# A change to a kernel

A Trainium2 kernel in raw Bass. Each change is traced through the code before it is run; then its result is given, and at the end why.

## The inputs

From the reference program:

~~~python
kernel_name = 'mk_macaron_d2_jaxref_r8_7416b0'
~~~

The reference program's inputs, by name, type and shape:

~~~text
L0_attn_x: float32 [4, 1024, 128]
L0_attn_Wq: float32 [128, 128]
L0_attn_bq: float32 [128]
L0_attn_Wk: float32 [128, 128]
L0_attn_bk: float32 [128]
L0_attn_Wv: float32 [128, 128]
L0_attn_bv: float32 [128]
L0_attn_Wo: float32 [128, 128]
L0_attn_bo: float32 [128]
L0_attn_projection: float32 [16, 32, 8]
L0_ffn_expert_sel: float32 [32, 128]
L0_ffn_keys: float32 [32, 128, 64]
L0_ffn_values: float32 [32, 64, 128]
L1_attn_P_q: float32 [16, 128, 64]
L1_attn_P_k: float32 [16, 128, 64]
L1_attn_P_v: float32 [16, 128, 64]
L1_attn_P_o: float32 [16, 128, 64]
L1_ffn_Wg: float32 [128, 8]
L1_ffn_W1: float32 [8, 128, 512]
L1_ffn_b1: float32 [8, 512]
L1_ffn_W2: float32 [8, 512, 128]
L1_ffn_b2: float32 [8, 128]
~~~

## The kernel

This version passes the check below. Parts that the changes do not touch are left out, as marked.

~~~python
from contextlib import ExitStack
from dataclasses import dataclass
from typing import Callable
import concourse.bass as bass
from concourse import mybir
F32 = mybir.dt.float32
F32R = mybir.dt.float32r
BF16 = mybir.dt.bfloat16
I32 = mybir.dt.int32
U32 = mybir.dt.uint32
ALU = mybir.AluOpType
ACT = mybir.ActivationFunctionType
# ... lines 13 to 17 left out
BT = 4
BLK = BT * P
NB = T // BLK
# ... lines 21 to 73 left out
def build(nc, I, out):
# ... lines 75 to 109 left out
    before = sb("before", [P, P], BF16)
    onesb = sb("onesb", [P, P], BF16)
# ... lines 112 to 130 left out
    mv = sb("mv", [P, BT, 2], F32)
    var, rs, rt = (sb(n, [P, BT], F32) for n in ("var", "rs", "rt"))
# ... lines 133 to 136 left out
    def bank(k):
        return psum[:, k, :]
# ... lines 139 to 154 left out
    def ln_step(e, i, k, step, xn_ready, nt=BT):
        xn = ed[:].rearrange("p k t d -> p (k t) d")
        v, y, z = var[:, 0:nt], rs[:, 0:nt], rt[:, 0:nt]
        if k > 0:
            e.wait_ge(step, (LN_STEPS - 1) * i + k)
# ... lines 160 to 163 left out
        elif k == 1:
            apart(e, spare_v)
            for t in range(nt):
                last = e.bn_aggr(mv[:, t, :], st[:, t, :])
        elif k == 2:
            last = e.tensor_scalar(v, mv[:, 0:nt, 1], LN_EPS, None, ALU.add)
# ... lines 170 to 173 left out
        elif k == LN_STEPS - 1:
            for t in range(nt):
                last = e.tensor_scalar(xn[:, t, :], x[:, bass.ds(i * nt + t, 1), :].rearrange("p a d -> p (a d)"),
                                       mv[:, t, 0:1], rs[:, t:t + 1], ALU.subtract, ALU.mult)
# ... lines 178 to 183 left out
        last.then_inc(xn_ready if k == LN_STEPS - 1 else step, 1)
# ... lines 185 to 197 left out
    def deviations(dve, then, some=slice(0, NT)):
# ... lines 199 to 202 left out
        for _ in range(3):
# ... lines 204 to 222 left out
    def split_pe(pe, S, beside=None):
# ... lines 224 to 280 left out
    def setup():
# ... lines 282 to 287 left out
        names = ("measured", "step", "set", "xn_ready", "xT_done", "xT_out", "xh_done", "filled", "logit_done", "gate_in", "max_done",
                 "top_set", "rest_set", "gate_set", "rest_done", "folds_out", "raw_read")
        S = {n: sem("op_" + n) for n in names}
# ... lines 291 to 323 left out
        def gpsimd(pool):
# ... lines 325 to 338 left out
            then(pool.memset(before[:], 1.0))
            select(before[:], [[1, P]], 0, -1, ALU.is_gt, 0.0)
            pool.memset(onesb[:], 1.0)
# ... lines 342 to 373 left out
            def rest_of(k, part, parts):
                hi, lo, w = weights[k]
                pool.wait_ge(cast, k + 1)
                step = w.shape[1] // parts
                some = slice(part * step, (part + 1) * step)
# ... lines 379 to 500 left out
                if i == 6:
                    round_weights(2, w_load, NLOAD)
                if i == 7:
                    little_ones()
            for k in range(4):
                fold(k)
        def choose(dve, k, parts=(0, 1, 2)):
            if 0 in parts:
                dve.wait_ge(S["gate_in"], k + 1)
            choose_gates(dve, k, S, gtok[k % ROOMS], left, parts)
        def late_dve(dve, i, j):
            if CHOSEN + i < NB and j in (6, 8, 10):
                choose(dve, CHOSEN + i, (j // 2 - 3,))
        def vector(dve):
            n = 0
            def then(ins):
                nonlocal n
                n += 1
                ins.then_inc(S["step"], 1)
                dve.wait_ge(S["step"], n)
            def roots(h):
                some = slice(h * NT // 2, (h + 1) * NT // 2)
                deviations(dve, then, some)
                dve.tensor_copy(kept_rs[:, some], y_all[:, some])
                dve.scalar_tensor_tensor(kept_nb[:, some], aggr[:, some, 0], -1.0, y_all[:, some], ALU.mult, ALU.mult
                                         ).then_inc(S["set"], 1)
            dve.memset(spare_v[:], 0.0).then_inc(zeroed, 1)
            dve.wait_ge(zeroed, 1)
            for a in range(ROOMS):
                last = dve.memset(gtok[a][:, :, E0:], FILL)
            last.then_inc(S["filled"], 1)
            dve.wait_ge(S["filled"], 1)
            for i in range(NB):
                dve.wait_ge(x_load[i * XL // NB], 16)
                measure(dve, i, S["measured"])
                if i % HALF:
                    gather(dve, i - 1, S["measured"])
                if i % HALF == HALF - 1:
                    then(gather(dve, i, S["measured"]))
                    roots(i // HALF)
            for k in range(CHOSEN):
                choose(dve, k)
            dve.wait_ge(tr_done, 1)
            dve.wait_ge(a_hi, 1)
            dve.tensor_tensor(wg_centred[:], rawG[:], bank(B_M)[:, BLK // 2:BLK // 2 + E1], ALU.subtract)
        return Stage(S, tensor, scalar, vector, gpsimd, sync), late_dve
    top8 = sb("top8", [P, BT, 8], F32)
    GW = E0 + 8 - TOP0
    ROOMS, CHOSEN = 3, 5
    FILL = -1.0
    def product3(pe, dst, wh, wl, i, start=True, stop=True):
        pe.matmul(dst, wh, xl[:, blk(i)], start=start, stop=False)
        pe.matmul(dst, wl, xh[:, blk(i)], start=False, stop=False)
        return pe.matmul(dst, wh, xh[:, blk(i)], start=False, stop=stop)
    def wait_past(e, semaphore, count):
        if not isinstance(count, int) or count > 0:
            e.wait_ge(semaphore, count)
    def choice_rooms():
        some = row[:].rearrange("p s c w -> p (s c w)")
        rooms = [some[:, a * BT * GW:(a + 1) * BT * GW].rearrange("p (t e) -> p t e", t=BT) for a in range(ROOMS + 1)]
        return rooms[:ROOMS], rooms[ROOMS]
    def choose_gates(dve, k, S, gtok, left, parts=(0, 1, 2)):
        if 0 in parts:
            apart(dve, spare_v)
            for t in range(BT):
                last = dve.max(top8[:, t, :], gtok[:, t, 0:E0])
            last.then_inc(S["max_done"], 1)
        if 1 in parts:
            dve.wait_ge(S["max_done"], k + 1)
            dve.memset(top8[:, :, TOP0:], FILL).then_inc(S["top_set"], 1)
            dve.wait_ge(S["top_set"], k + 1)
            apart(dve, spare_v)
            for t in range(BT):
                last = dve.match_replace(left[:, t, :], top8[:, t, :], gtok[:, t, :], 0.0)
            last.then_inc(S["rest_set"], 1)
        if 2 in parts:
            dve.wait_ge(S["rest_set"], k + 1)
            dve.tensor_tensor(gate[:, blk(k, BT), :], gtok[:, :, 0:E0], left[:, :, 0:E0], ALU.subtract).then_inc(S["gate_set"], 1)
    m16 = sb("m16", [P, 2 * E1, NT], BF16)
    eq, rest = (sb(n, [P, BT, E1], F32) for n in ("eq", "rest"))
    most, top_at = sb("most", [P, BT], F32), sb("top_at", [P, BT], F32)
    run, place = sb("run", [P, (E1 + 1) * 2 * BT], F32), sb("place", [P, E1, 2 * BT], F32)
    taken, shift = sb("taken", [P, E1], F32), sb("shift", [P, E1], F32)
    row_sum, row_no = sb("row_sum", [P, 2, BT], F32), sb("row_no", [P, 2, 2, BT], I32)
    row_at = sb("row_at", [P, SPARSE + 2], I32)
    CHOOSE, COUNT_AT = 19, 11
    PLACES = CHOOSE - COUNT_AT
    RAW_AT = 2 * P
    N = NT * E1
    L, G = (own[:, k, :].rearrange("p (t e) -> p t e", t=NT) for k in range(2))
    before_all, upto, pos = later[:, 0:1], later[:, 1:1 + 2 * N], later[:, 0:2 * N]
    pos2 = pos.rearrange("p (e t) -> p e t", t=NT)
    pos4 = pos2.rearrange("p (c e) t -> p c e t", c=2)
    base = pos2[:, :, 0]
    ends = later[:, 0:(2 * E1 + 1) * NT].rearrange("p (e t) -> p e t", t=NT)[:, :, 0]
    A = later[:, 4 * N:5 * N].rearrange("p (t e) -> p t e", t=NT)
    tmp = later[:, 6 * N:8 * N].rearrange("p (c e t) -> p c e t", c=2, e=E1)
    adj, both, sums, s1, s2 = (later[:, 8 * N + a:8 * N + a + w] for a, w in ((0, 2 * E1), (16, 2 * E1), (32, 2 * NT), (96, NT),
                                                                             (128, NT)))
    sums = sums.rearrange("p (c t) -> p c t", c=2)
    near = hg[:, 1, 0:32 * E1].rearrange("p (b e) -> p b e", e=E1)
    blocks, last_of, shifted, found, first_of = (
        hg[:, 1, 32 * E1 + a:32 * E1 + a + w] for a, w in ((0, E1), (16, E1), (32, 32), (64, 32), (96, 32)))
    def choose_step(dve, i, k, S, found):
        four = blk(i, BT)
        if k < COUNT_AT:
            step = S["pick_step"]
            wait_past(dve, step, COUNT_AT * i + k)
        else:
            step = S["place_step"]
            wait_past(dve, step, PLACES * i + k - COUNT_AT)
        if k == 0:
            dve.wait_ge(S["logit_done"], i + 1)
        if k == COUNT_AT:
            dve.wait_ge(S["counted"], i + 1)
        if k == CHOOSE - 2 and i >= 2:
            dve.wait_ge(S["sent"][i % 2], 16 * 2 * BT * (i // 2))
        def wide(v):
            return v[:].unsqueeze(2).to_broadcast([P, BT, E1])
        raw = found[:, RAW_AT:RAW_AT + BT * E1].rearrange("p (t e) -> p t e", t=BT)
        below = L[:, four, :]
        back8 = iota8[:].unsqueeze(1).to_broadcast([P, BT, E1])
        m1, m2 = (m16[:, c * E1:(c + 1) * E1, four].rearrange("p e t -> p t e") for c in range(2))
        before_e, behind_e = (run[:].rearrange("p (e k) -> p e k", e=E1 + 1)[:, a:a + E1, 0] for a in range(2))
        if k == 0:
            last = dve.tensor_reduce(most[:], raw, AX.X, ALU.max)
        elif k == 1:
            last = dve.tensor_tensor(below, raw, wide(most), ALU.subtract)
        elif k == 2:
            last = dve.scalar_tensor_tensor(eq[:], below, 0.0, back8, ALU.is_equal, ALU.mult)
        elif k in (3, 9):
            last = dve.tensor_reduce(top_at[:], eq[:], AX.X, ALU.min)
        elif k in (4, 10):
            last = dve.tensor_tensor(m1 if k == 4 else m2, back8, wide(top_at), ALU.is_equal)
        elif k == 5:
            last = dve.scalar_tensor_tensor(rest[:], m1, -3e38, below, ALU.mult, ALU.add)
        elif k == 6:
            last = dve.tensor_reduce(most[:], rest[:], AX.X, ALU.max)
        elif k == 7:
            last = dve.tensor_tensor(eq[:], rest[:], wide(most), ALU.is_equal)
        elif k == 8:
            last = dve.tensor_tensor(eq[:], eq[:], back8, ALU.mult)
        elif k == 11:
            last = dve.tensor_tensor_scan(run[:, 1:1 + 2 * E1 * BT], onesb[:, 0:1].to_broadcast([P, 2 * E1 * BT]),
                                          found[:, 2 * E1 * BT:4 * E1 * BT], 0.0, ALU.mult, ALU.add)
        elif k == 12:
            last = dve.tensor_tensor(shift[:], taken[:], before_e, ALU.subtract)
        elif k == 13:
            last = dve.tensor_tensor(place[:].rearrange("p e k -> p (e k)"), run[:, 0:2 * E1 * BT], found[:, 0:2 * E1 * BT],
                                     ALU.add)
        elif k == 14:
            last = dve.tensor_tensor(place[:], place[:], shift[:].unsqueeze(2).to_broadcast([P, E1, 2 * BT]), ALU.add)
        elif k == 15:
            v = place[:].rearrange("p e (c t) -> p e c t", c=2)
            last = dve.tensor_tensor(v, v, m16[:, :, four].rearrange("p (c e) t -> p e c t", c=2), ALU.mult)
        elif k == 16:
            last = dve.tensor_reduce(row_sum[:], place[:].rearrange("p e (c t) -> p c t e", c=2), AX.X, ALU.add)
        elif k == 17:
            last = dve.tensor_copy(row_no[:, i % 2], row_sum[:])
        else:
            last = dve.tensor_tensor(taken[:], shift[:], behind_e, ALU.add)
        last.then_inc(step, 1)
    def row_of(i):
        return row[:] if i % 2 else row_even
    def wait_sent(e, S, i):
        if i >= 2:
            e.wait_ge(S["sent"][i % 2], 16 * 2 * BT * (i // 2))
    def fill_row(act, i, t, S):
        if t == 0:
            act.wait_ge(S["scaled"], i + 1)
            wait_sent(act, S, i)
        at = i * BT + t
        last = act.activation(row_of(i)[:, t, :, 0:P], x[:, at:at + 1, :].to_broadcast([P, 2, P]), ACT.Identity,
                              bias=kept_nb[:, at:at + 1], scale=kept_rs[:, at:at + 1])
        last.then_inc(S["filled"], 1)
    def tag_rows(dve, i, S):
        wait_sent(dve, S, i)
        dve.tensor_copy(row_of(i)[:, :, :, P:].bitcast(I32), answer[:, :, blk(i, BT)].rearrange("p c t -> p t c").unsqueeze(3)
                        ).then_inc(S["tagged"], 1)
    def send_rows(pool, i, S, paced):
        if i >= 1:
            pool.wait_ge(S["spaced"], i)
        pool.wait_ge(S["place_step"], PLACES * i + PLACES - 1)
        pool.wait_ge(S["filled"], BT * (i + 1))
        pool.wait_ge(S["tagged"], i + 1)
        apart(pool, spare_p).then_inc(S["spaced"], 1)
        for t in range(BT):
            for c in range(2):
                if t or c:
# ... lines 690 to 695 stand in the diff
            pe.matmul(bank(k), m[:], m16[:].rearrange("p e t -> p (e t)"), start=True, stop=True).then_inc(S["all_counted"], 1)
    def experts(dve, S):
        n = 0
        def then(ins):
            nonlocal n
            n += 1
            ins.then_inc(S["end_step"], 1)
            dve.wait_ge(S["end_step"], n)
        dve.wait_ge(S["place_step"], PLACES * NB)
        then(dve.scalar_tensor_tensor(blocks, iota[:, 0:E1], -float(REGION), taken[:], ALU.mult, ALU.add))
        then(dve.tensor_scalar(whole[:], blocks, float(BLK - 1), None, ALU.add))
        then(dve.tensor_scalar(whole[:], whole[:], BLK.bit_length() - 1, None, ALU.logical_shift_right))
        then(dve.tensor_copy(blocks, whole[:]))
        then(dve.tensor_tensor_scan(last_of, onesb[:, 0:1].to_broadcast([P, E1]), blocks, 0.0, ALU.mult, ALU.add))
        then(dve.tensor_scalar(shifted, iota[:], -1.0, None, ALU.add))
        then(dve.tensor_tensor(near, shifted.unsqueeze(2).to_broadcast([P, 32, E1]),
                               last_of.unsqueeze(1).to_broadcast([P, 32, E1]), ALU.is_ge))
        then(dve.tensor_reduce(found, near, AX.X, ALU.add))
        then(dve.tensor_tensor(near, near, blocks.unsqueeze(1).to_broadcast([P, 32, E1]), ALU.mult))
        then(dve.tensor_reduce(first_of, near, AX.X, ALU.add))
        then(dve.tensor_tensor(first_of, shifted, first_of, ALU.subtract))
        then(dve.tensor_scalar(first_of, first_of, float(BLK), None, ALU.mult))
        then(dve.scalar_tensor_tensor(first_of, found, float(E1), first_of, ALU.is_lt, ALU.mult))
        then(dve.scalar_tensor_tensor(first_of, found, float(REGION), first_of, ALU.mult, ALU.add))
        then(dve.tensor_scalar(found, found, float(E1 - 1), None, ALU.min))
        dve.tensor_copy(row_at[:], first_of[:, 0:SPARSE + 2])
        dve.tensor_copy(expert_of[:], found[:, 0:SPARSE + 2]).then_inc(S["listed"], 1)
    def positions(dve, S):
        n = 0
        def then(ins):
            nonlocal n
            n += 1
            ins.then_inc(S["pos_step"], 1)
            dve.wait_ge(S["pos_step"], n)
        dve.wait_ge(S["g_done"], NB)
        dve.memset(before_all, 0.0)
        dve.wait_ge(S["all_counted"], 2)
        then(dve.tensor_tensor_scan(upto, onesb[:, 0:1].to_broadcast([P, NT * 2 * E1]), bank(3), 0.0, ALU.mult, ALU.add))
        then(dve.tensor_tensor(both, ends[:, 1:], ends[:, 0:2 * E1], ALU.subtract))
        then(dve.tensor_scalar(adj[:, 0:E1], base[:, 0:E1], -1.0, None, ALU.mult))
        then(dve.tensor_tensor(adj[:, E1:], both[:, 0:E1], base[:, E1:], ALU.subtract))
        dve.tensor_tensor(pos, pos, bank(2), ALU.add).then_inc(S["sorted"], 1)
    def answer_weights(dve, S):
        n = 0
        def then(ins):
            nonlocal n
            n += 1
            ins.then_inc(S["weight_step"], 1)
            dve.wait_ge(S["weight_step"], n)
        def wide(v):
            return v.unsqueeze(2).to_broadcast([P, NT, E1])
        M1, M2 = (m16[:, k * E1:(k + 1) * E1, :].rearrange("p e t -> p t e") for k in range(2))
        then(dve.tensor_tensor(pos2, pos2, adj[:].unsqueeze(2).to_broadcast([P, 2 * E1, NT]), ALU.add))
        then(dve.tensor_reduce(s1, G, AX.X, ALU.add))
        then(dve.reciprocal(s2, s1))
        then(dve.tensor_tensor(G, G, wide(s2), ALU.mult))
        then(dve.tensor_tensor(A, M1, M2, ALU.add))
        then(dve.tensor_tensor(A, A, G, ALU.mult))
        then(dve.tensor_reduce(s1, A, AX.X, ALU.add))
        then(dve.tensor_scalar(s1, s1, GATE_EPS, None, ALU.add))
        then(dve.reciprocal(s2, s1))
        then(dve.tensor_tensor(G, G, wide(s2), ALU.mult))
        then(dve.scalar_tensor_tensor(pos, pos, float(CAP), m16[:].rearrange("p e t -> p (e t)"), ALU.is_lt, ALU.mult))
        for c in range(2):
            then(dve.tensor_tensor(tmp[:, c], pos4[:, c], G.rearrange("p t e -> p e t"), ALU.mult))
        then(dve.tensor_reduce(sums, tmp.rearrange("p c e t -> p c t e"), AX.X, ALU.add))
        dve.tensor_scalar(weight2[:], sums, 0.5, None, ALU.mult).then_inc(S["weighted"], 1)
    def blank_rows(sp, blanked):
        with sp.Fori(0, ROWS // BLK) as k:
            sp.dma_start(rows[blk(k), :].rearrange("(t p) w -> p t w", p=P),
                         blank[:].unsqueeze(1).to_broadcast([P, BT, ROW])).then_inc(blanked, 16)
        sp.wait_ge(blanked, 16 * (ROWS // BLK))
    PAIRS = H1 // 2
    B_O = (4, 7)
    def heads_sems():
# ... lines 771 to 831 left out
    def gated(ph, ahead, choose_late, nf, up, dn, scale):
        names = ["up_done", "g_done", "g_copied", "hg_done", "hi_done", "lo_dve", "lo_pool", "dn_done", "oT_ready",
                 "back_done", "added", "xn_ready", "xT_done", "xh_done", "xl_done", "step", "blanked"]
        S = {n: sem(f"{ph}_{n}") for n in names}
# ... lines 836 to 877 left out
        def normalise(dve, i, k):
# ... lines 879 to 882 left out
            ln_step(dve, i, k, S["step"], S["xn_ready"])
# ... lines 884 to 1033 left out
    def sort_sems(ph, first):
        names = ("up_done", "g_done", "g_copied", "hid_done", "dn_done", "oT_ready", "back_done", "added", "step", "root", "scaled",
# ... lines 1036 to 1039 left out
        S = {n: sem(f"{ph}_{n}") for n in names}
        S["sent"] = [sem(f"{ph}_sent{a}") for a in range(2)]
# ... lines 1042 to 1063 left out
    def sorted_ffn(S, nf, up, dn, relu, scale, first=False, ahead=None, closing=None, weights=None, used=()):
# ... lines 1065 to 1092 left out
        def tensor(pe):
# ... lines 1094 to 1098 left out
                    last = pe.matmul(bank(B_TURN)[:, t * E0:(t + 1) * E0], later[:, blk(i * BT + t, P)], sel32[:], start=True, stop=True)
                last.then_inc(S["routed"], 1)
            def gates_of(i):
                wait_past(pe, S["g_copied"], i)
                if first:
                    pe.wait_ge(S["gate_set"], i + 1)
                else:
                    pe.wait_ge(ahead["p_kept"], i // (NB // BATCH) + 1)
                spread_gates(pe, bank(B_G), i).then_inc(S["g_done"], 1)
            def up_product(i, j):
                n = i * nf + j
                wait_past(pe, S["hid_done"], n - len(B_UP) + 1)
                if first and j == 0 and i < 2:
                    pe.wait_ge(ahead["xl_done"], 1 if i == 0 else NB)
                product3(pe, bank(B_UP[n % len(B_UP)]), col(up[0], j), col(up[1], j), i).then_inc(S["up_done"], 1)
            def down_product(i, j):
                n = i * nf + j
                if j == 0:
                    wait_past(pe, S["oT_ready"], i - 1)
                pe.wait_ge(S["hid_done"], n + 1)
                if first and n == 0:
                    pe.wait_ge(weights, 16 * (P // E0))
                pe.matmul(bank(B_OUT[i % 2]), col(dn, j), hidden[:, n % HID, :], start=(j == 0), stop=(j == nf - 1)
                          ).then_inc(S["dn_done"], 1)
            def back(k):
                pe.wait_ge(S["oT_ready"], k + 1)
                wait_past(pe, S["xT_copied"], k)
                if first:
                    pe.wait_ge(S["gate_in"], min(k + 2, NB))
                for t in range(BT):
                    last = pe.transpose(tiles(B_TURN)[:, t, :], oT[:, t * P:(t + 1) * P], ident[:])
                last.then_inc(S["back_done"], 1)
            def turn_x(k):
                pe.wait_ge(S["added"], k + 1)
                for t in range(BT):
                    last = pe.transpose(tiles(B_TURN)[:, t, :], x[:, k * BT + t, :], ident[:])
                last.then_inc(S["xT_done"], 1)
            def logits_of(k):
                pe.wait_ge(S["xT_copied"], k + 1)
                if k >= 1:
                    pe.wait_ge(S["place_step"], PLACES * (k - 1) + 3)
                for t in range(BT):
                    at = RAW_AT + t * E1
                    last = pe.matmul(bank(B_R)[:, at:at + E1], xT[:, t * P:(t + 1) * P], wg_centred[:], start=True, stop=True)
                last.then_inc(S["logit_done"], 1)
            def count(k):
                pe.wait_ge(S["pick_step"], COUNT_AT * (k + 1))
                chosen = m16[:, :, blk(k, BT)].rearrange("p (c e) t -> p e c t", c=2)
                w = 2 * E1 * BT
                for a, m in enumerate((before, onesb)):
                    last = pe.matmul(bank(B_R)[:, a * w:(a + 1) * w], m[:], chosen, start=True, stop=True)
                last.then_inc(S["counted"], 1)
            for i in range(PERIODS):
                for j in range(nf):
                    if i < NB:
                        up_product(i, j)
                    if i == 0 and closing:
                        closing.tensor(pe, j)
                    if not first and i == 0 and j == 2:
                        gates_of(0)
                    for k, m in behind(i, j):
                        down_product(k, m)
                    if first and j == ROUTE and i < NB - 1:
                        route(i + 1)
                    if j == GATES_AT and i < NB - 1:
                        gates_of(i + 1)
                    for k in last_apart(i, j, COUNT, LAST_COUNT):
                        count(k)
                    for k in blocks_at(i, j, LOGIT):
                        logits_of(k)
                    for k in blocks_at(i, j, TURN):
                        turn_x(k)
                    for k in blocks_at(i, j, BACK):
                        back(k)
            if first:
                heads_pe(pe, H)
            pe.wait_ge(S["hid_done"], NB * nf)
            pe.wait_ge(S["g_copied"], NB)
            count_all(pe, S)
        def scalar(act):
            def copy_gates(i):
                act.wait_ge(S["g_done"], i + 1)
                wait_past(act, S["hid_done"], (i - 1) * nf)
                act.activation(hg[:, 1 - i % 2, :], bank(B_G), ACT.Copy).then_inc(S["g_copied"], 1)
            def evacuate(k):
                act.wait_ge(S["dn_done"], nf * (k + 1))
                wait_past(act, S["back_done"], k)
                act.activation(oT, bank(B_OUT[k % 2]), ACT.Copy, scale=scale).then_inc(S["oT_ready"], 1)
            def copy_xT(k):
                act.wait_ge(S["xT_done"], k + 1)
                wait_past(act, S["logit_done"], k)
                act.activation(xT, bank(B_TURN), ACT.Copy).then_inc(S["xT_copied"], 1)
            def squash(i):
                act.wait_ge(S["routed"], i + 1)
                wait_past(act, S["gate_set"], i)
                act.activation(gtok[:, :, 0:E0], bank(B_TURN)[:, 0:P].rearrange("p (t e) -> p t e", t=BT), ACT.Sigmoid
                               ).then_inc(S["gate_in"], 1)
            if not first:
                copy_gates(0)
            for i in range(PERIODS):
                for j in range(nf):
                    if i == 0 and closing:
                        closing.scalar(act, j)
                    if first and j == MOE_AT and i == 0:
                        act.wait_ge(ahead["added"], NB)
                    if first and j == MOE_AT and i < E1:
                        moe_high(act, M, i)
                    if first and j == SQUASH and i < NB - 1:
                        squash(i + 1)
                    for k in blocks_at(i, j, COPY):
                        copy_xT(k)
                    for k in blocks_at(i, j, ROOT):
                        deviation(act, k, S)
                    for k in blocks_at(i, j, EVAC):
                        evacuate(k)
                    for t in range(BT):
                        for k in blocks_at(i, j, FILL + t):
                            fill_row(act, k, t, S)
                    if j == GATES_AT + 1 and i < NB - 1:
                        copy_gates(i + 1)
            if first:
                act.wait_ge(M["split"], E1)
                act.wait_ge(S["gate_set"], NB)
                heads_high(act, H)
                heads_deal(act, H)
# ... lines 1224 to 1229 stand in the diff
                dve.wait_ge(S["up_done"], n + 1)
                if j == 0:
                    dve.wait_ge(S["g_copied"], i + 1)
                wait_past(dve, S["dn_done"], n - HID + 1)
                raw, gates_now, out = bank(B_UP[n % len(B_UP)]), hg[:, 1 - i % 2, :], hidden[:, n % HID, :]
                if relu:
                    last = dve.scalar_tensor_tensor(out, raw, 0.0, gates_now, ALU.max, ALU.mult)
                else:
                    last = dve.tensor_tensor(out, raw, gates_now, ALU.mult)
                last.then_inc(S["hid_done"], 1)
            def add_residual(k):
                dve.wait_ge(S["back_done"], k + 1)
                xb = x[:, blk(k, BT), :]
                dve.tensor_tensor(xb, xb, tiles(B_TURN), ALU.add).then_inc(S["added"], 1)
            dve.tensor_scalar(taken[:], iota[:, 0:E1], float(REGION), None, ALU.mult).then_inc(S["r_init"], 1)
            dve.memset(run[:, 0:1], 0.0).then_inc(S["r_init"], 1)
            dve.wait_ge(S["r_init"], 2)
            def choose(i, parts=(0, 1, 2)):
                if 0 in parts:
                    dve.wait_ge(S["gate_in"], i + 1)
                    wait_past(dve, S["step"], NORMS * (i - 1))
                    if i == 1:
                        dve.wait_ge(ahead["step"], NORMS * NB)
                choose_gates(dve, i, S, gtok, left, parts)
            if first:
                dve.memset(gtok[:, :, E0:], FILL).then_inc(S["cleared"], 1)
                dve.wait_ge(S["cleared"], 1)
            for i in range(PERIODS):
                for j in range(nf):
                    if i < NB:
                        apply_gates(i, j)
                    if i == 0 and closing:
                        closing.vector(dve, j)
                    for k in last_apart(i, j, PLACE, LAST_PLACE):
                        for n in range(COUNT_AT, CHOOSE):
                            choose_step(dve, k, n, S, bank(B_R))
                    for part, at in enumerate(CHOICE):
                        if first and j == at and i < NB - 1:
                            choose(i + 1, (part,))
                    for n in range(COUNT_AT):
                        for k in blocks_at(i, j, PICK[n]):
                            choose_step(dve, k, n, S, bank(B_R))
                    for k in blocks_at(i, j, TAG):
                        tag_rows(dve, k, S)
                    for k in blocks_at(i, j, ADD):
                        add_residual(k)
                    for n in range(NORMS):
                        for k in blocks_at(i, j, NORM[n]):
                            measure_step(dve, k, n, S)
            experts(dve, S)
            dve.wait_ge(S["step"], NORMS * NB)
            dve.tensor_tensor(L, L, kept_rs[:].unsqueeze(2).to_broadcast([P, NT, E1]), ALU.mult).then_inc(S["logits_scaled"], 1)
            positions(dve, S)
        def gpsimd(pool):
            def paced(k, m):
                return min(nf * (k + 1) + PLACE + 2 + m * nf // 8, NB * nf)
            if first:
                moe_low(pool, M, 0)
            else:
                pool.wait_ge(ahead["blanked"], 16 * (ROWS // BLK))
            for k in range(NB):
                if first and k + 1 < E1:
                    moe_low(pool, M, k + 1)
                send_rows(pool, k, S, paced)
                if k == 0:
                    for one in used:
                        pool.sem_clear(one)
            if first:
                pool.wait_ge(S["spaced"], NB)
                apart(pool, spare_p).then_inc(S["spaced"], 1)
        def sync(sp):
            if first:
                moe_load(sp, M)
                sp.wait_ge(S["dn_done"], NB * nf)
                heads_load(sp, H, S)
        S["heads"] = H
# ... lines 1306 to 1308 left out
    NORMS = 8
    def measure_step(dve, k, n, S):
        v, y0, z = var[:], rs[:], rt[:]
# ... lines 1312 to 1314 left out
        wait_past(dve, S["step"], NORMS * k + n)
# ... lines 1316 to 1321 left out
        elif n == 1:
            apart(dve, spare_v)
            for t in range(BT):
                last = dve.bn_aggr(mv[:, t, :], st[:, t, :])
        elif n == 2:
            last = dve.tensor_scalar(v, mv[:, :, 1], LN_EPS, None, ALU.add)
# ... lines 1328 to 1335 left out
        else:
            dve.scalar_tensor_tensor(kept_nb[:, blk(k, BT)], mv[:, :, 0], -1.0, y, ALU.mult, ALU.mult
                                     ).then_inc(S["scaled"], 1)
            last = apart(dve, spare_v)
        last.then_inc(S["step"], 1)
    def deviation(act, k, S):
        act.wait_ge(S["step"], NORMS * k + 2)
        act.activation(rs[:], mv[:, :, 1], ACT.Sqrt, bias=ln_eps[:]).then_inc(S["root"], 1)
# ... lines 1344 to 1352 left out
        S = {n: sem(f"a0_{n}") for n in names}
# ... lines 1354 to 1575 left out
    def linear_q(ahead, end_pe, end_dve, gates):
        names = ("q_done", "squared", "nn_done", "rooted", "n_set", "s_done", "relu_done", "num_done", "den_done", "num_set", "den_step",
                 "den_set", "d_turned", "inv", "wide", "w_turned", "o_ready", "y_done", "added", "step", "root", "scaled", "xn_ready",
                 "xT_done", "xT_out", "xl_done")
        S = {n: sem(f"a0q_{n}") for n in names}
# ... lines 1581 to 1762 left out
        def vector(dve):
# ... lines 1764 to 1777 left out
            for i in range(OWN_STEPS):
# ... lines 1779 to 1785 left out
                if i == CHOOSE_AT:
                    dve.wait_ge(S["step"], NORMS * (i - 3) + 2)
# ... lines 1788 to 1798 left out
                if there(i - 3):
                    for k in range(3, NORMS):
# ... lines 1801 to 1804 left out
        def late_dve(dve, j):
# ... lines 1806 to 1817 left out
            if j == 4:
                for k in range(6, NORMS):
# ... lines 1820 to 1830 left out
            if j == 8:
                for k in range(5, NORMS):
# ... lines 1833 to 1838 left out
    def experts_sems(ph):
        names = ("up_done", "act_done", "hi_done", "lo_done", "dn_done", "xt_done", "xh_done", "xl_done", "w_up", "w_dn",
                 "b1_set", "b2_set", "oT_ready", "back_done", "y_out", "spaced", "weight_step", "weighted")
        S = {n: sem(f"{ph}_{n}") for n in names}
        for n in ("x_load", "to_load", "y_sent"):
            S[n] = [sem(f"{ph}_{n}{a}") for a in range(2)]
        return S
    def moe_experts(S, before):
# ... lines 1847 to 1857 left out
        class Block:
            def __init__(self, g, c, loop):
                self.g, self.c, self.loop = g, c, loop
                self.n, self.odd, self.half = 2 * g + c, c % 2, g + c // 2
            def there(self):
                return self.loop or 0 <= self.c < SPARSE
            def past(self, k):
                return self.loop or self.c >= k
            def __add__(self, k):
                return Block(self.g, self.c + k, self.loop)
        def iterations(e, one):
            for c in (-1, 0, 1):
                one(Block(0, c, False))
            with e.Fori(1, (SPARSE - 1) // 2) as g:
                for a in range(2):
                    one(Block(g, a, True))
            for c in range(SPARSE - 1, SPARSE + 2):
                one(Block(0, c, False))
        def sync(sp):
            def rows_from(sp, b):
                first = sp.value_load(row_at[0:1, bass.ds(b.n + 1, 1)], min_val=0, max_val=ROWS - BLK)
                return rows[bass.ds(first, BLK), :].rearrange("(t p) w -> p t w", p=P)
            def one(b):
                nxt, back = b + 1, b + -2
                if nxt.there():
                    if nxt.past(2):
                        sp.wait_ge(S["xt_done"], nxt.n - 1)
                    sp.dma_start(x_in[:, nxt.odd], rows_from(sp, nxt)[:, :, 0:P]).then_inc(x_load[nxt.odd], 16)
                if back.there():
                    if back.past(2):
                        sp.wait_ge(y_sent[back.odd], 16 * BT * back.half)
                    sp.dma_start(answer_to[:, back.odd, :].unsqueeze(2), rows_from(sp, back)[:, :, P:].bitcast(I32),
                                 allow_slow_non_contiguous=True).then_inc(to_load[back.odd], 16)
            sp.wait_ge(before["listed"], 1)
            for a in range(2):
                sp.wait_ge(before["sent"][a], 16 * 2 * BT * (NB // 2))
            iterations(sp, one)
        def tensor(pe):
            def turn(b):
                pe.wait_ge(x_load[b.odd], 16 * (b.half + 1))
                if b.past(1):
                    pe.wait_ge(S["xl_done"], b.n)
                for t in range(BT):
                    last = pe.transpose(tiles(B_XT)[:, t, :], x_in[:, b.odd, t, :], ident[:])
                last.then_inc(S["xt_done"], 1)
            def up(b, j):
                n = b.n * Q + j
                if b.past(1):
                    pe.wait_ge(S["act_done"], n - Q + 1)
                if j == 0:
                    pe.wait_ge(S["xl_done"], b.n + 1)
                    pe.wait_ge(S["w_up"], b.n + 1)
                dst, cols = bank(B_UP[j]), slice(j * P, (j + 1) * P)
                high, low = (w_now[:, b.odd, k, cols] for k in (0, 1))
                pe.matmul(dst, high, xb[:, b.odd, 1], start=True, stop=False)
                pe.matmul(dst, low, xb[:, b.odd, 0], start=False, stop=False)
                pe.matmul(dst, high, xb[:, b.odd, 0], start=False, stop=True).then_inc(S["up_done"], 1)
            def down(b, j):
                if j == 0:
                    pe.wait_ge(S["w_dn"], b.n + 1)
                    if b.past(2):
                        pe.wait_ge(S["oT_ready"], b.n - 1)
                pe.wait_ge(S["lo_done"], b.n * Q + j + 1)
                dst, cols = bank(B_OUT[b.odd]), slice(j * P, (j + 1) * P)
                high, low = (w_now[:, b.odd, k, cols] for k in (2, 3))
                pe.matmul(dst, low, hh[:, j, :], start=(j == 0), stop=False)
                pe.matmul(dst, high, hl[:, j, :], start=False, stop=False)
                pe.matmul(dst, high, hh[:, j, :], start=False, stop=(j == Q - 1)).then_inc(S["dn_done"], 1)
            def back(b):
                pe.wait_ge(S["oT_ready"], b.n + 1)
                if b.past(1):
                    pe.wait_ge(S["y_out"], b.n)
                for t in range(BT):
                    last = pe.transpose(tiles(B_BACK)[:, t, :], yT[:, t * P:(t + 1) * P], ident[:])
                last.then_inc(S["back_done"], 1)
            def one(b):
# ... lines 1934 to 1939 stand in the diff
                        down(b + -1, j)
# ... lines 1941 to 1946 stand in the diff
                n = b.n * Q + j
                act.wait_ge(S["up_done"], n + 1)
                if j == 0:
                    act.wait_ge(S["b1_set"], b.n + 1)
                if b.past(1):
                    act.wait_ge(S["lo_done"], n - Q + 1)
                act.activation(hid[j], bank(B_UP[j]), ACT.Gelu, bias=b1_now[:, b.odd, j:j + 1]
                               ).then_inc(S["act_done"], 1)
            def high(b, j):
                n = b.n * Q + j
                act.wait_ge(S["act_done"], n + 1)
                if b.past(1):
                    act.wait_ge(S["dn_done"], n - Q + 1)
                act.activation(hh[:, j, :], hid[j], ACT.Copy).then_inc(S["hi_done"], 1)
            def evacuate(b):
                act.wait_ge(S["dn_done"], b.n * Q + Q)
                act.wait_ge(S["b2_set"], b.n + 1)
                if b.past(1):
                    act.wait_ge(S["back_done"], b.n)
                act.activation(yT, bank(B_OUT[b.odd]), ACT.Identity, bias=b2_now[:, b.odd:b.odd + 1]
                               ).then_inc(S["oT_ready"], 1)
            def next_high(b):
                act.wait_ge(S["xt_done"], b.n + 1)
                if b.past(2):
                    act.wait_ge(S["up_done"], (b.n - 1) * Q)
                act.activation(xb[:, b.odd, 0], bank(B_XT), ACT.Copy).then_inc(S["xh_done"], 1)
            def one(b):
                for j in range(Q):
                    if j == 0 and (b + 1).there():
                        next_high(b + 1)
                    if b.there():
                        activate(b, j)
                    if j == 0 and (b + -1).there():
                        high(b + -1, Q - 1)
                    if j >= 1 and b.there():
                        high(b, j - 1)
                    if j == 0 and (b + -2).there():
                        evacuate(b + -2)
            act.wait_ge(before["sorted"], 1)
            iterations(act, one)
        def vector(dve):
            def low(b, j):
                n = b.n * Q + j
                dve.wait_ge(S["hi_done"], n + 1)
                if b.past(1):
                    dve.wait_ge(S["dn_done"], n - Q + 1)
                dve.tensor_tensor(hl[:, j, :], hid[j], hh[:, j, :].bitcast(F32), ALU.subtract
                                  ).then_inc(S["lo_done"], 1)
            def up_weights(b, e, k):
                if k == 0 and b.past(2):
                    dve.wait_ge(S["up_done"], (b.n - 1) * Q)
                    dve.wait_ge(S["up_done"], 1)
                last = dve.tensor_copy(w_now[:, b.odd, k], m_up[:, k, bass.ds(e * F1, F1)])
                if k == 1:
                    last.then_inc(S["w_up"], 1)
                    dve.tensor_copy(b1_now[:, b.odd, :], b1c[:, bass.ds(e * Q, Q)]).then_inc(S["b1_set"], 1)
            def down_weights(b, e, k):
                if k == 0 and b.past(2):
                    dve.wait_ge(S["dn_done"], (b.n - 1) * Q)
                    dve.wait_ge(S["dn_done"], 1)
                last = dve.tensor_copy(w_now[:, b.odd, 2 + k], m_dn[:, k, bass.ds(e * F1, F1)])
                if k == 1:
                    last.then_inc(S["w_dn"], 1)
            def answer_bias(b, e):
                if b.past(2):
                    dve.wait_ge(S["oT_ready"], b.n - 1)
                    dve.wait_ge(S["oT_ready"], 1)
                dve.tensor_copy(b2_now[:, b.odd:b.odd + 1], b2c[:, bass.ds(e, 1)]).then_inc(S["b2_set"], 1)
            def next_low(b):
                dve.wait_ge(S["xh_done"], b.n + 1)
                dve.tensor_tensor(xb[:, b.odd, 1], bank(B_XT), xb[:, b.odd, 0].bitcast(F32), ALU.subtract
                                  ).then_inc(S["xl_done"], 1)
            def leave(b):
                dve.wait_ge(S["back_done"], b.n + 1)
                if b.past(2):
                    dve.wait_ge(y_sent[b.odd], 16 * BT * b.half)
                dve.tensor_copy(y_row[:, b.odd], tiles(B_BACK)).then_inc(S["y_out"], 1)
            def one(b):
# ... lines 2025 to 2028 left out
                opening = not b.loop and b.c == -1
                if opening:
                    up_weights(nxt, e_next, 0)
                    up_weights(nxt, e_next, 1)
                    if before["heads"]:
                        dve.wait_ge(before["spaced"], NB + 1)
                        heads_low(dve, before["heads"])
# ... lines 2036 to 2051 left out
            dve.wait_ge(before["listed"], 1)
            dve.wait_ge(before["sorted"], 1)
            iterations(dve, one)
            dve.wait_ge(before["exp_done"], 1)
            answer_weights(dve, S)
        def gpsimd(pool):
# ... lines 2058 to 2071 left out
            pool.wait_ge(before["spaced"], NB + (before["heads"] is not None))
# ... lines 2073 to 2075 left out
    def moe_combine(before, S, beside=None):
# ... lines 2077 to 2089 left out
        def sync(sp):
            for a in range(2):
                sp.wait_ge(before["y_sent"][a], 16 * BT * ((SPARSE + 1 - a) // 2))
# ... lines 2093 to 2096 left out
        def scalar(act):
            act.wait_ge(before["weighted"], 1)
# ... lines 2099 to 2103 left out
            act.activation(var[:], mv[:, :, 1], ACT.Sqrt, bias=ln_eps[:])
# ... lines 2105 to 2141 left out
            act.activation(rt[:], mv[:, :, 1], ACT.Exp)
# ... lines 2143 to 2148 left out
        def vector(dve):
            CHAIN = 6
            def chain(part, k):
# ... lines 2152 to 2157 left out
                else:
                    dve.wait_ge(S["step"], (CHAIN - 1) * part + k)
# ... lines 2160 to 2171 left out
                last.then_inc(S["shifted" if k == CHAIN - 1 else "step"], 1)
# ... lines 2173 to 2181 left out
            dve.wait_ge(before["weighted"], 1)
# ... lines 2183 to 2259 left out
        S = {n: sem(f"a1_{n}") for n in names}
# ... lines 2261 to 2540 left out
    def program():
# ... lines 2542 to 2551 left out
        names = ("scaled", "summed", "added", "step", "measured", "gathered", "root", "shifted", "xn_act", "xn_dve", "xT_done", "xh_done",
# ... lines 2553 to 2566 left out
        with nc.Block() as block:
            @block.sync
            def _(sp):
# ... lines 2570 to 2581 left out
            def _(pe):
# ... lines 2583 to 2594 left out
            def _(act):
# ... lines 2596 to 2607 left out
            def _(dve):
# ... lines 2609 to 2620 left out
            def _(pool):
# ... lines 2622 to 2654 left out
~~~

## The check

Each version is built for the chip and then run in the instruction-level simulator with its race detector on. The run must end, and the outputs must be finite and agree with the reference within bounds. A version can fail by a data race, a semaphore race, a deadlock, NaN or inf, wrong values, a read of memory that it has not written, or a refusal by the build. The simulator fills memory that was never written with NaN and refuses most reads of bytes that still belong to an earlier tile. The race detector takes semaphore waits and drains, with what follows from them, as order. Queue order serves between TensorE's matmuls and transposes, except in the row-tile case below; on another engine it does not order a compute instruction's write after an earlier compute instruction's read, whatever the distance. It also counts as data races, when nothing orders them, two engines on one PSUM bank and 32-partition quadrant, reads included; two matmuls from different row tiles of one tiling mode into one bank and quadrant; and two Pool instructions in which different Q7 cores both read or both write the same 16 partitions, the cores being counted from each operand's start partition. A wait on an engine's compute instruction covers its earlier compute instructions. Most reads of SBUF or PSUM bytes last written under another tensor's name are refused, padding included.

## Change 1, to the kernel above

~~~diff
--- before.py
+++ after.py
@@ -690,6 +690,9 @@
                     pool.wait_ge(S["up_done"], paced(i, 2 * t + c))
                 pool.indirect_dma_start(rows, bass.IndirectOffsetOnAxis(ap=row_no[:, i % 2, c, t:t + 1], axis=0),
                                         row_of(i)[:, t, c, :], None).then_inc(S["sent"][i % 2], 16)
+    def keep_awake(pe, times):
+        for _ in range(times):
+            pe.matmul(bank(0), onesb[:], m16[:].rearrange("p e t -> p (e t)"), start=True, stop=True)
     def count_all(pe, S):
         pe.wait_ge(S["place_step"], PLACES * NB)
         for k, m in ((2, before), (3, onesb)):
@@ -1224,6 +1227,8 @@
                 heads_turned(act, H)
             act.wait_ge(S["logits_scaled"], 1)
             act.activation(G, L, ACT.Exp).then_inc(S["exp_done"], 1)
+            act.wait_ge(S["step"], NORMS * NB)
+            act.activation(rs[:], mv[:, :, 1], ACT.Gelu)
         def vector(dve):
             def apply_gates(i, j):
                 n = i * nf + j
@@ -1934,6 +1939,8 @@
                 for j in range(Q):
                     if j == 0 and (b + 1).there():
                         turn(b + 1)
+                    if j == 0 and not b.loop and b.c == -1:
+                        keep_awake(pe, 3)
                     if b.there():
                         up(b, j)
                     if (b + -1).there():
@@ -1941,6 +1948,9 @@
                     if j == 1 and (b + -2).there():
                         back(b + -2)
             pe.wait_ge(before["sorted"], 1)
+            for a in range(2):
+                pe.wait_ge(before["sent"][a], 16 * 2 * BT * (NB // 2))
+            keep_awake(pe, 7)
             iterations(pe, one)
         def scalar(act):
             def activate(b, j):
~~~

### Trace

1. Hunks, in order.
- New helper `keep_awake(pe, times)`: matmuls with `onesb` stationary and `m16` flattened as moving operand, output the whole of `bank(0)`, `start=True, stop=True`, no semaphore.
- `scalar` of `sorted_ffn`: after the Exp, a wait on `S["step"]` for `NORMS * NB`, then a Gelu from `mv[:, :, 1]` into `rs`.
- `tensor` of `moe_experts`, inside `one`: `keep_awake(pe, 3)` at `j == 0` of block `c == -1`, after `turn(0)`.
- Same function, before `iterations`: waits on both `before["sent"]` semaphores, then `keep_awake(pe, 7)`.

2. Operand legality. `m16` is `[P, 2 * E1, NT]` in BF16 and `onesb` is `[P, P]` in BF16. The offsets of `adj` and `both` (16 apart, width `2 * E1`) and of `sums` and `s1` (64 apart, width `2 * NT`) give E1 = 8 and NT = 32. The output is 2·8·32 = 512 fp32 columns, one full 2 KiB bank; the Trainium skill's PSUM page allows one bank per matmul. `count_all` issues the same operands into bank 3. Legal.

3. Are `onesb` and `m16` written before the first `keep_awake`? The masks come from `choose_step` k = 4 and 10 on DVE. The PE line `pe.wait_ge(before["sorted"], 1)` stands above the new matmuls, and `sorted` is incremented by the last DVE instruction of `positions`, behind every pick. `onesb` was already used by `count` and `count_all`. No DVE write of `m16` is printed in the experts phase; `answer_weights` only reads it. Initialised and ordered.

4. Can the new waits on `sent` block for ever? They ask for 16·2·BT·(NB//2) = 16·2·4·4 = 512 with NB = 8. `send_rows` issues 8 DMAs of 16 per block, and each parity owns 4 blocks: 8·4·16 = 512, exactly the final total. In `send_rows`, Pool's inputs from other engines are `place_step`, `filled`, `tagged` and `up_done` paced by at most `NB * nf`. All come from work ahead of the PE's wait. Sync waits for the same values. No other increment can satisfy a full total, so neither a cycle nor an ambiguous wait appears.

5. A clear of `sent` or `step` under the new waits? The printed clear is `pool.sem_clear(one)` over `used`, on Pool in `sorted_ffn` after `send_rows(pool, 0, ...)`, which waits on that phase's PE `up_done` and ACT `filled`. Both come ahead of the new waits on their own engines, so this clear is harmless only if `used` holds neither `sent` nor `step`. Which semaphores `used` holds is left out, so that part stays open.

6. Who else touches bank 0 during the seven matmuls? Banks 2 and 3 are read by DVE before `sorted`. The PE has passed `hid_done` NB·nf and `g_copied` NB, and DVE's `step` total stands behind every `added`, which in turn stands behind ACT's evacuations. `xT` copies precede `logit_done` and hence the picks. One loose end is ACT's `heads_turned`: `sorted` does not follow it by any printed line, so a read of bank 0 there would collide. The only printed heads banks are `B_O = (4, 7)`; the other heads lines are left out.

7. The three matmuls at c = -1: does anything live sit in bank 0? `turn(0)` has just filled `B_XT`, which ACT `next_high` and DVE `next_low` are about to read. If `B_XT` were 0 this would be a race. Its definition is left out. `up(0, 0)` comes later on the same PE with `start=True`, `down` starts at `j == 0` with `start=True`, and `back` transposes afresh, so bank 0 serving as an up, output or back bank loses nothing. ACT first reads an up bank after `up_done` 1, issued after the dummies. All tiles span 128 rows, so PE queue order suffices. The `c == -1` block exists once, outside `Fori`.

8. Gelu into `rs`: DVE may still read `rs` as `y0`? The last `measure_step` increments `step` to `NORMS * NB` by `apart`, behind the last use. ACT waits for that value, so reads of `rs` and the writing of `mv` are finished. `step` reaches it before `logits_scaled`, so the wait adds no cycle. `mv` was written by `bn_aggr`, so the input is finite.

9. Later writers of `rs` and `mv`: DVE's `next_low` waits on `xh_done`, from ACT instructions behind the Gelu, so DVE work after the experts is ordered. In the printed experts and answer weights no DVE line touches `rs` or `mv`. That use closes.

10. Forecast: no printed line yields a fault. The riskiest access is the write of `bank(0)` beside `B_XT` and ACT's heads reads; the printed side is closed by `pe.wait_ge(before["sorted"], 1)`, with the bank numbers unseen. A pass is expected, with a bank conflict as the residual risk.

Verdict before the run: it passes the check (chance of passing: 80 in 100).

### Result

The version passed the check. It also gave the right result on a Trainium2 chip.

## Why change 1 passed

A near version failed with a semaphore race:

~~~text
SemaphoreRace: PE (I-4091) waits for semaphore $212 f1_sent1 >= 480, which can be met by Pool (I-19302) (incremented it to 400), Pool (I-19306) (incremented it to 416), Pool (I-19310) (incremented it to 432), Pool (I-19314) (incremented it to 448), Pool (I-19318) (incremented it to 464), Pool (I-19322) (incremented it to 480) and also by Pool (I-19310) (incremented it to 432), Pool (I-19314) (incremented it to 448), Pool (I-19318) (incremented it to 464), Pool (I-19322) (incremented it to 480), Pool (I-19326) (incremented it to 496), Pool (I-19330) (incremented it to 512): on hardware the wait may pass after either.
~~~

From that version to this one:

~~~diff
--- before.py
+++ after.py
@@ -578,5 +578,4 @@
             dve.tensor_tensor(gate[:, blk(k, BT), :], gtok[:, :, 0:E0], left[:, :, 0:E0], ALU.subtract).then_inc(S["gate_set"], 1)
     m16 = sb("m16", [P, 2 * E1, NT], BF16)
-    before_512 = m16[:].rearrange("p e t -> p (e t)")
     eq, rest = (sb(n, [P, BT, E1], F32) for n in ("eq", "rest"))
     most, top_at = sb("most", [P, BT], F32), sb("top_at", [P, BT], F32)
@@ -692,9 +691,7 @@
                 pool.indirect_dma_start(rows, bass.IndirectOffsetOnAxis(ap=row_no[:, i % 2, c, t:t + 1], axis=0),
                                         row_of(i)[:, t, c, :], None).then_inc(S["sent"][i % 2], 16)
-    WARM_SENDS, WARM = 6, 18
-    def warm_up(pe, S):
-        pe.wait_ge(S["sent"][(NB - 1) % 2], 16 * (2 * BT * (NB // 2) - 2 * BT + WARM_SENDS))
-        for _ in range(WARM):
-            pe.matmul(bank(0), onesb[:], before_512, start=True, stop=True)
+    def keep_awake(pe, times):
+        for _ in range(times):
+            pe.matmul(bank(0), onesb[:], m16[:].rearrange("p e t -> p (e t)"), start=True, stop=True)
     def count_all(pe, S):
         pe.wait_ge(S["place_step"], PLACES * NB)
@@ -1182,5 +1179,4 @@
             pe.wait_ge(S["g_copied"], NB)
             count_all(pe, S)
-            warm_up(pe, S)
         def scalar(act):
             def copy_gates(i):
@@ -1944,4 +1940,6 @@
                     if j == 0 and (b + 1).there():
                         turn(b + 1)
+                    if j == 0 and not b.loop and b.c == -1:
+                        keep_awake(pe, 3)
                     if b.there():
                         up(b, j)
@@ -1951,4 +1949,7 @@
                         back(b + -2)
             pe.wait_ge(before["sorted"], 1)
+            for a in range(2):
+                pe.wait_ge(before["sent"][a], 16 * 2 * BT * (NB // 2))
+            keep_awake(pe, 7)
             iterations(pe, one)
         def scalar(act):
~~~

The place that could most easily have broken is the PE's wait on the row sends. Each parity of `sent` collects 4 blocks of 8 indirect DMAs, 16 per DMA, so 512 at the end. The new lines wait for `16 * 2 * BT * (NB // 2)`, which is 16·2·4·4 = 512: every increment must have arrived, so no other set can meet it.

The near version's `warm_up` asked for `2 * BT * (NB // 2) - 2 * BT + WARM_SENDS` = 32 − 8 + 6 = 30 sends, 480. The first 384 come from three blocks that the row-reuse waits settle earlier. The last block then issues eight DMAs without a wait for completion between them, and any six of them can make up the rest of 480. The message shows both sets: those up to 480, and those from 432 to 512.

The deciding rule is the message's, that a wait must not be meetable by different increments, unless those it did not count are ordered after the wait or after the counted ones. The Trainium skill's DMA page gives the ground: each DMA's engines finish independently, and DMAs in flight on one semaphore can fill each other's count.

The matmuls now also stand behind `pe.wait_ge(before["sorted"], 1)`, after DVE's last `m16` write and its bank 2 and 3 reads.

The trace in hindsight. The forecast was right. Step 4 decided it: it recounted 8·4·16 = 512 against the wait and said that no other increment can satisfy a full total, which is exactly what the near version's 480 lacked. Steps 5, 6 and 7 rested partly on left-out lines: the contents of `used`, the banks of the heads code and `B_XT`. The pass shows no conflict reported on bank 0 in the checked run; the value of `B_XT` itself stays unprinted. Step 10 ranked the bank 0 write as riskiest, while the near run shows the `sent` count was as delicate.

To carry over. When a wait is added on a semaphore that several in-flight DMAs share, compare its count with all increments that may be outstanding: the full total can be met in one way only, a part of the last batch in several, unless the uncounted increments are ordered after the wait or after the counted ones.
